# A change to a kernel

A Trainium2 kernel in raw Bass for eight cores. Each change is traced through the code before it is run; then its result is given, and at the end why.

## The inputs

The reference program's inputs, by name, type and shape, before any split over the cores:

~~~text
x: float32 [64, 64, 256]
ctx_2048: float32 [64, 64, 256]
L0_xattn_ln_w: float32 [256]
L0_xattn_ln_b: float32 [256]
L0_xattn_wq: float32 [2048, 256]
L0_xattn_wq_scale: float32 []
L0_xattn_q_in_scale: float32 [256]
L0_xattn_wqx: float32 [2048, 256]
L0_xattn_wqx_scale: float32 []
L0_xattn_qx_in_scale: float32 [256]
L0_xattn_wk: float32 [1024, 256]
L0_xattn_wk_scale: float32 []
L0_xattn_k_in_scale: float32 [256]
L0_xattn_wv: float32 [1024, 256]
L0_xattn_wv_scale: float32 []
L0_xattn_v_in_scale: float32 [256]
L0_xattn_w_kv_x: float32 [2048, 256]
L0_xattn_qln_w: float32 [128]
L0_xattn_qln_b: float32 [128]
L0_xattn_kln_w: float32 [128]
L0_xattn_kln_b: float32 [128]
L0_xattn_qxln_w: float32 [128]
L0_xattn_qxln_b: float32 [128]
L0_xattn_kxln_w: float32 [128]
L0_xattn_kxln_b: float32 [128]
L0_xattn_wproj: float32 [256, 4096]
L0_xattn_proj_w_scale: float32 []
L0_xattn_proj_in_scale: float32 []
L0_xattn_proj_smooth: float32 [4096]
L0_ffn_gate_w: float32 [8, 256]
L0_ffn_w1: float32 [8, 256, 176]
L0_ffn_w3: float32 [8, 256, 176]
L0_ffn_w2: float32 [8, 176, 256]
L0_ffn_sw1: float32 [256, 352]
L0_ffn_sw3: float32 [256, 352]
L0_ffn_sw2: float32 [352, 256]
~~~

## The kernel

This version passes the check below. Parts that the changes do not touch are left out, as marked.

~~~python
from contextlib import ExitStack
import concourse.bass as bass
from concourse import mybir
F32 = mybir.dt.float32
F16 = mybir.dt.float16
BF16 = mybir.dt.bfloat16
U16 = mybir.dt.uint16
ALU = mybir.AluOpType
ACT = mybir.ActivationFunctionType
AX = mybir.AxisListType
P = 128
H = 256
KC = H // P
NH, G = 16, 8
E, I, SI = 8, 176, 352
# ... lines 16 to 19 left out
BLK = 512
# ... lines 21 to 50 left out
def bass_xattn_moe(nc, x, cond, wqT, wkT, wvT, wqxT, wkvT, wprojT, w1T, w3T, w2, gateT, vecs, in_rows, out):
    es = ExitStack()
    with es:
        def sb(name, shape, dt=F32):
            return es.enter_context(nc.sbuf_tensor(name, shape, dt))
        def sem(name):
            return es.enter_context(nc.semaphore(name))
# ... lines 58 to 87 left out
        yln = sb("yln", [P, H])
        zln = sb("zln", [P, H])
        zT = sb("zT", [P, KC, P])
        condT = sb("condT", [P, KC, P])
        xs = sb("xs", [P, 4, KC, P], BF16)
        xm = sb("xm", [P, 4, KC, P], BF16)
        xq = sb("xq", [P, 4, KC, P], BF16)
        xp = sb("xp", [P, 4, 2, KC, P], F16)
        raw = sb("raw", [P, 2, 12, P])
        stats = sb("stats", [P, 2, 12, 6])
        st_a = sb("st_a", [P, 12])
        st_b = sb("st_b", [P, 12])
        minus_mean = sb("minus_mean", [P, 2, 12])
        shift = sb("shift", [P, 2, 12])
        rstd = sb("rstd", [P, 2, 12])
        qkT = sb("qkT", [P, 12, P])
        vals = sb("vals", [P, 4, BLK])
        smax = sb("smax", [P, 8])
        shifted = sb("shifted", [P, 8, 64])
        ex = sb("ex", [P, 8, 64])
# ... lines 108 to 114 stand in the diff
        x1 = sb("x1", [P, H])
        x1keep = sb("x1keep", [P, H])
        f_stat = sb("f_stat", [P, 6])
        f_mv = sb("f_mv", [P, 2])
        f_r = sb("f_r", [P, 1])
        xn = sb("xn", [P, H])
        xnT = sb("xnT", [P, 2, KC, P])
        g_col = sb("g_col", [P, 8])
        g_sh = sb("g_sh", [P, E])
        g_ex = sb("g_ex", [P, E])
        g_sc = sb("g_sc", [P, E])
        g_gt = sb("g_gt", [P, E, E])
        g_eq = sb("g_eq", [P, E, E])
        g_rank = sb("g_rank", [P, E])
        g_sel = sb("g_sel", [P, E])
        comb = sb("comb", [P, E])
        rest = sb("rest", [P, E])
        comb3 = sb("comb3", [P, 4, 32], BF16)
        combT = sb("combT", [P, P], BF16)
        combs = sb("combs", [P, 2 * NU, P])
        th = sb("th", [P, DEPTH, 2, P])
# ... lines 136 to 142 stand in the diff
        s_wkv = [sem(f"wkv_in{j}") for j in range(2)]
        s_wp = [sem(f"wproj_in{j}") for j in range(4)]
        s_up = sem("wup_in")
        s_rows = sem("scale_rows_in")
        const_step = sem("const_step")
        tab_step = sem("tab_step")
        pad_zeroed = sem("pad_zeroed")
        apart = sem("apart")
        x_in, c_in, r_in, out_sent = sem("x_in"), sem("cond_in"), sem("res_in"), sem("out_sent")
        z_transposed, c_transposed = sem("z_transposed"), sem("cond_transposed")
        proj_done, qk_transposed, scores_done = sem("proj_done"), sem("qk_transposed"), sem("scores_done")
        p_transposed, pv_done, o_done = sem("p_transposed"), sem("pv_done"), sem("o_done")
        xn_transposed, gate_done, comb_transposed = sem("xn_transposed"), sem("gate_done"), sem("comb_transposed")
        spread_done, up_done, down_done = sem("spread_done"), sem("up_done"), sem("down_done")
        zT_ready, condT_ready, raw_ready, v_ready = sem("zT_ready"), sem("condT_ready"), sem("raw_ready"), sem("v_ready")
        qkT_ready, exp_done, pT_ready, cat_scaled = sem("qkT_ready"), sem("exp_done"), sem("pT_ready"), sem("cat_scaled")
        xnT_ready, gexp_done, combT_ready = sem("xnT_ready"), sem("gate_exp_done"), sem("combT_ready")
        combs_ready, tanh_done = sem("combs_ready"), sem("tanh_done")
        first_in = sem("first_in")
        ln1_step, xqkv_step, xx_step = sem("ln1_step"), sem("xqkv_step"), sem("xx_step")
# ... lines 163 to 168 left out
        def by(per, t, k):
            return max(0, min(per * t + k, per * TILES))
        def has(t, j=0):
            return 0 <= 4 * t + j < QUADS
        def ffn(t):
            return 0 <= t < TILES
        def in_drain(f):
            return f >= TILES - 2
        def last_tile(f):
            return f == TILES - 1
        def ups(f, j, place):
            if not ffn(f):
                return ()
            return (UP_AT_LAST if last_tile(f) else UP_AT_DRAIN if in_drain(f) else UP_AT).get((j, place), ())
        def gates(f, j, place):
            if not ffn(f):
                return ()
            return (GATE_AT_LAST if last_tile(f) else GATE_AT_DRAIN if in_drain(f) else UP_AT).get((j, place), ())
        def tanhs(f, j, place):
            if not ffn(f):
                return ()
            return (TANH_AT_LAST if last_tile(f) else TANH_AT_DRAIN if in_drain(f) else UP_AT).get((j, place), ())
        def earlier(u):
            return u + DEPTH * ((NU - 1 - u) // DEPTH)
        def downs(f, j, place):
# ... lines 194 to 201 stand in the diff
            banks = (V_BANK, P_BANK[1], P_BANK[0], H_BANK) if last_tile(f) else (H_BANK, *P_BANK) if in_drain(f) else (H_BANK,)
            return bank[banks[u % len(banks)]]
        def run(eng, step):
            for j in (0, 1, 2, 3):
                step(-1, j)
            for t in range(TILES + 2):
                for j in range(4):
                    step(t, j)
        def spread_to(f, q, a, b):
            where = (T_BANK[0], S_BANK, T_BANK[1], T_BANK[0]) if last_tile(f) else (T_BANK[0], Y_BANK, T_BANK[0], T_BANK[0])
            return bank[where[q]][:, P * a:P * b]
        block = es.enter_context(nc.Block())
        @block.sync
        def _(sp):
            sp.dma_start(xin[:, :], x[0:P, :]).then_inc(x_in, 16)
            sp.dma_start(scale_rows[:, :, :], in_rows.rearrange("p (a n) -> p a n", a=4)).then_inc(s_rows, 16)
            sp.dma_start(vec[:, :], vecs).then_inc(s_vec, 16)
            def load_kv(h):
                for c0 in (512 * h, 1024 + 512 * h):
# ... lines 221 to 260 left out
        def _(pool):
            done = [0]
            def made(instruction):
                instruction.then_inc(const_step, 1)
                done[0] += 1
                pool.wait_ge(const_step, done[0])
# ... lines 267 to 277 left out
            made(pool.memset(minus_half[:, :], -0.5))
            load_attn(0, TK, wkT, 0, 512)
            load_attn(0, TQ, wqT, 0, 1024)
            def identity(m):
                made(pool.memset(m[:, :], 0.0))
                made(pool.affine_select(out=m[:, :], in_=m[:, :], compare_op=ALU.not_equal, fill=1.0, base=0,
                                        pattern=[[-1, P]], channel_multiplier=1))
            identity(ident)
            load_attn(0, TV, wvT, 0, 512)
            def expert_band(q):
                rows = expert_rows[32 * q:32 * q + 32, :]
                made(pool.affine_select(out=rows, in_=rows, compare_op=ALU.is_ge, fill=0.0, base=0,
                                        pattern=[[1, 2 * NU * P]], channel_multiplier=-I))
                made(pool.affine_select(out=rows, in_=rows, compare_op=ALU.is_ge, fill=0.0, base=I - 1,
                                        pattern=[[-1, 2 * NU * P]], channel_multiplier=I))
            def setup_later(t, j):
                if (t, j) == (-1, 0):
                    made(pool.memset(eps_head[:, :, :], P * EPS))
                if (t, j) == (-1, 1):
                    load_self(1)
# ... lines 298 to 305 stand in the diff
                if (t, j) == (0, 2):
                    load_proj(2)
                    load_proj(3)
                if (t, j) == (0, 3):
                    made(pool.memset(expert_rows[:, :], 1.0))
                    expert_band(0)
                if (t, j) == (1, 0):
                    pool.wait_ge(ln1_pow, by(4, t + 1, 2))
                    identity(ident16)
                    expert_band(1)
                if (t, j) == (1, 1):
                    pool.wait_ge(ln1_pow, by(4, t + 1, 4))
                    expert_band(2)
                if (t, j) == (1, 2):
                    made(pool.memset(tri[:, :, :], 1.0))
                    pool.wait_ge(p_ready, by(4, t, j))
                    made(pool.affine_select(out=tri[:, :, :], in_=tri[:, :, :], compare_op=ALU.is_ge, fill=0.0, base=-1,
                                            pattern=[[1, E], [-1, E]], channel_multiplier=0))
                    made(pool.memset(comb3[:, :, :], 0.0))
                    made(pool.memset(comb3[:, 0, E:NE], 0.5))
# ... lines 326 to 329 left out
            def step(t, j):
# ... lines 331 to 347 left out
                if has(t, j):
# ... lines 349 to 351 left out
                    t2, j2 = back(t, j, 2)
                    pool.wait_ge(xhat_ready, by(4, t2, j2 + 1))
                    pool.wait_ge(xhat_act, by(4, t2, j2 + 1))
# ... lines 355 to 379 left out
                t1, j1 = back(t, j, 1)
                if has(t1, j1):
                    pool.wait_ge(exp_done, by(4, t1, j1 + 1))
                    pool.wait_ge(soft_step, by(16, t1, 4 * j1 + 4))
                    t2, j2 = back(t, j, 2)
                    pool.wait_ge(p_transposed, by(4, t2, j2 + 1))
# ... lines 386 to 407 left out
        def _(act):
            act.wait_ge(const_step, 1)
            act.activation(g_ex[:, :], minus_half[:, 0:E], ACT.Exp)
            act.wait_ge(tab_step, 3)
            def step(t, j):
                b = j % 2
                t1, j1 = back(t, j, 1)
                t2, j2 = back(t, j, 2)
                cross1 = j1 >= 2
                def evac_T(blk):
                    ln = (V_KXLN if cross1 else V_KLN) if blk == 0 else (V_QXLN if cross1 else V_QLN)
                    act.wait_ge(qk_transposed, by(12, t1, 3 * j1 + blk + 1))
                    if blk == 0:
                        act.wait_ge(scores_done, by(4, t2, j2 + 1))
                    tb = T_BANK[blk % 2]
                    act.activation(qkT[:, 4 * blk:4 * blk + 4, :].rearrange("p a b -> p (a b)"), bank[tb][:, :],
                                   ACT.Identity, scale=ln_scale[:, (ln - V_QLN) // 2:(ln - V_QLN) // 2 + 1],
                                   bias=vec[:, ln + 1:ln + 2]).then_inc(qkT_ready, 1)
                def evac_raw(blk):
                    act.wait_ge(proj_done, by(16, t, 4 * j + blk + 1))
                    act.wait_ge(qk_transposed, by(12, t2, 3 * j2 + blk + 1))
                    act.activation(raw[:, b, 4 * blk:4 * blk + 4, :].rearrange("p a b -> p (a b)"),
                                   bank[P_BANK[blk % 2]][:, :], ACT.Copy).then_inc(raw_ready, 1)
                def evac_values():
# ... lines 432 to 438 stand in the diff
                    if q == 0:
                        act.wait_ge(act_ready, by(NU, t - 3, NU))
                    n = min(4, 2 * NU - 4 * q)
                    act.wait_ge(spread_done, by(NB, t - 2, q + 1))
                    act.activation(combs[:, 4 * q:4 * q + n, :].rearrange("p c n -> p (c n)"),
                                   spread_to(t - 2, q, 0, n), ACT.Copy).then_inc(combs_ready, 1)
# ... lines 445 to 456 stand in the diff
                    f = t - 2
                    for u in tanhs(f, j, place):
                        act.wait_ge(up_done, by(NU, f, u + 1))
                        if u >= DEPTH:
                            act.wait_ge(gated, by(14, f, 2 * (u - DEPTH) + 1))
                        else:
                            act.wait_ge(gated, by(14, f - 1, 2 * earlier(u) + 1))
                        act.activation(th[:, u % DEPTH, :, :].rearrange("p c n -> p (c n)"), up_bank(f, u)[:, 0:256], ACT.Tanh,
                                       scale=0.5).then_inc(tanh_done, 1)
                if has(t, j):
                    evac_raw(0)
                if has(t1, j1):
                    evac_T(0)
                if has(t, j):
                    evac_raw(1)
                if has(t1, j1):
                    evac_T(1)
                if has(t, j):
                    evac_raw(2)
                if has(t1, j1):
                    evac_T(2)
                if ffn(t - 2) and not last_tile(t - 2) and j == 1:
                    spread_out(1)
                tanh("early")
                if ffn(t - 1) and j == 3:
                    act.wait_ge(xn_transposed, by(1, t - 1, 1))
                    act.wait_ge(up_done, by(NU, t - 3, NU))
                    act.activation(xnT[:, (t - 1) % 2, :, :].rearrange("p c n -> p (c n)"), bank[T_BANK[0]][:, 0:H],
                                   ACT.Copy).then_inc(xnT_ready, 1)
# ... lines 486 to 495 stand in the diff
                    act.wait_ge(xqkv_step, by(8, t, 1))
                    for c in range(KC):
                        last = act.activation(zT[:, c, :], bank[T_BANK[0]][:, c * P:c * P + P], ACT.Identity,
                                              scale=vec[:, V_LNW + c:V_LNW + c + 1], bias=vec[:, V_LNB + c:V_LNB + c + 1])
                    last.then_inc(zT_ready, 1)
                if has(t) and j == 0:
                    act.wait_ge(c_transposed, by(1, t, 1))
                    act.wait_ge(proj_done, by(16, t - 1, 16))
                    act.activation(condT[:, :, :].rearrange("p c n -> p (c n)"), bank[T_BANK[0]][:, 0:H],
                                   ACT.Copy).then_inc(condT_ready, 1)
                if j == 0:
                    scale_cat(0)
# ... lines 508 to 514 stand in the diff
                    act.activation(ex[:, :, :], shifted[:, :, :], ACT.Exp, scale=SCALE).then_inc(exp_done, 1)
                if j > 0:
                    evac_values()
                if j > 0:
                    scale_cat(0)
                if last_tile(t - 2) and j == 0:
                    spread_out(0)
                    spread_out(1)
                    spread_out(2)
                tanh("mid")
                if ffn(t - 2) and not last_tile(t - 2) and j == 0:
                    spread_out(0)
                if j == 0:
                    evac_values()
                if ffn(t - 1) and j == 3:
                    act.wait_ge(gate_step, by(17, t - 1, 2))
                    act.activation(g_ex[:, :], g_sh[:, :], ACT.Exp).then_inc(gexp_done, 1)
                if ffn(t - 2) and not last_tile(t - 2) and j == 1:
# ... lines 533 to 545 stand in the diff
        def _(dve):
            dve.memset(w_up[:, :, :, FI:256 * NU], 0.0).then_inc(pad_zeroed, 1)
            dve.memset(w_down[96:128, 2 * NU - 1, :], 0.0).then_inc(pad_zeroed, 1)
            in_scales = vec[:, V_IN:V_IN + 8].rearrange("p (a c) -> p a c", c=KC)
            def peaks():
                dve.wait_ge(s_rows, 16)
                dve.tensor_reduce(in_peak[:, :], scale_rows[:, :, :], AX.X, ALU.max, apply_absolute_value=True).then_inc(tab_step, 1)
            def tables():
                dve.wait_ge(tab_step, 1)
                dve.tensor_scalar(in_peak[:, :], in_peak[:, :], 1e-30, None, ALU.max).then_inc(tab_step, 1)
                dve.wait_ge(s_vec, 16)
                dve.reciprocal(inv_in[:, :], vec[:, V_IN:V_IN + 8])
                dve.reciprocal(inv_smooth[:, :], vec[:, V_SMOOTH:V_SMOOTH + 32])
                dve.tensor_scalar(ln_scale[:, :], vec[:, V_QLN:V_QLN + 8:2], float(P) ** 0.5, None, ALU.mult)
                dve.tensor_tensor(out_scale[:, :], vec[:, V_PW:V_PW + 1], vec[:, V_PI:V_PI + 1], ALU.mult).then_inc(tab_step, 1)
                dve.wait_ge(tab_step, 3)
                dve.reciprocal(in_unit[:, :], in_peak[:, :])
                dve.tensor_tensor(sigma[:, :], in_peak[:, :], vec[:, V_WS:V_WS + 4], ALU.mult).then_inc(tab_step, 1)
                dve.wait_ge(tab_step, 4)
                dve.tensor_tensor(in_factor[:, :, :], in_scales, in_unit[:, :].unsqueeze(2).broadcast_to([P, 4, KC]), ALU.mult)
# ... lines 566 to 570 left out
                dve.wait_ge(const_step, 4)
# ... lines 572 to 617 left out
            def step(t, j):
                b = j % 2
                t1, j1 = back(t, j, 1)
                t2, j2 = back(t, j, 2)
                t3, j3 = back(t, j, 3)
# ... lines 623 to 626 left out
                if has(t3, j3):
                    t4, j4 = back(t, j, 4)
                    clip, binade, magic, push, pull = quantise(
                        quant_step, t3, cat[:, :, :].rearrange(flat), catm[:, :, :].rearrange(flat),
                        catq[:, :, :].rearrange(flat), 20, 5 * j3,
                        lambda: dve.wait_ge(o_done, by(4, t4, j4 + 1)))
                def head_stats(blk):
# ... lines 634 to 636 left out
                    if blk == 0:
                        dve.wait_ge(rstd_step, by(44, t2, 11 * j2 + 11))
# ... lines 639 to 650 left out
                def finish(f):
# ... lines 652 to 655 left out
                    dve.tensor_tensor(yout[:, :], bank[Y_BANK][:, 0:H], (x1 if last_tile(f) else x1keep)[:, :], ALU.add)\
# ... lines 657 to 662 left out
                sc = bank[S_BANK][:, :].rearrange("p (g t) -> p g t", t=64)
# ... lines 664 to 693 left out
                    whole = "p a b c -> p (a b c)"
                    xclip, xbinade, xmagic, xpush, xpull = quantise(
                        xqkv_step, t + 1, xs[:, 0:3].rearrange(whole), xm[:, 0:3].rearrange(whole),
                        xq[:, 0:3].rearrange(whole), 8, 1, nothing)
                if has(t) and j == 0:
                    xclip, xbinade, xmagic, xpush, xpull = quantise(
                        xx_step, t, xs[:, 3].rearrange(flat), xm[:, 3].rearrange(flat),
                        xq[:, 3].rearrange(flat), 8, 1, nothing)
                    xhi, xlo = split_input(xx_step, t, (TX,))
                yhi = ylo = nothing
                if has(t) and has(t + 1) and j == 3:
                    yhi, ylo = split_input(xqkv_step, t + 1, (TQ, TK, TV))
                due = ffn(t - 2) and j == 0
                def rank_greater():
                    if due:
                        dve.wait_ge(gate_step, by(17, t - 2, 5))
                        dve.tensor_tensor(g_gt[:, :, :], sc_f, sc_e, ALU.is_gt).then_inc(gate_step, 1)
                def rank_equal():
                    if due:
# ... lines 713 to 719 stand in the diff
                    if due:
                        dve.wait_ge(gate_step, by(17, t - 2, 8))
                        dve.tensor_tensor(g_gt[:, :, :], g_gt[:, :, :], g_eq[:, :, :], ALU.add).then_inc(gate_step, 1)
                def rank_sum():
                    if due:
                        dve.wait_ge(gate_step, by(17, t - 2, 9))
                        dve.tensor_reduce(g_rank[:, :], g_gt[:, :, :], AX.X, ALU.add).then_inc(gate_step, 1)
                def select():
                    if due:
                        dve.wait_ge(gate_step, by(17, t - 2, 10))
                        dve.scalar_tensor_tensor(g_sel[:, :], g_rank[:, :], 1.5, g_sc[:, :], ALU.is_lt,
                                                 ALU.mult).then_inc(gate_step, 1)
                def select_sum():
                    if due:
                        dve.wait_ge(gate_step, by(17, t - 2, 11))
                        dve.tensor_reduce(g_col[:, 3:4], g_sel[:, :], AX.X, ALU.add).then_inc(gate_step, 1)
                def select_inverse():
                    if due:
                        dve.wait_ge(gate_step, by(17, t - 2, 12))
# ... lines 739 to 743 left out
                def weights_high():
                    if due:
                        dve.wait_ge(gate_step, by(17, t - 2, 14))
                        dve.wait_ge(comb_transposed, by(1, t - 3, 1))
                        dve.tensor_copy(comb3[:, 0, 0:E], comb[:, :]).then_inc(gate_step, 1)
                def weights_rest():
                    if due:
                        dve.wait_ge(gate_step, by(17, t - 2, 15))
                        dve.tensor_tensor(rest[:, :], comb[:, :], comb3[:, 0, 0:E], ALU.subtract).then_inc(gate_step, 1)
                def weights_middle():
                    if due:
                        dve.wait_ge(gate_step, by(17, t - 2, 16))
                        dve.tensor_copy(comb3[:, 1, 0:E], rest[:, :]).then_inc(gate_step, 1)
                def weights_low():
                    if due:
                        dve.wait_ge(gate_step, by(17, t - 2, 17))
                        dve.tensor_tensor(comb3[:, 2, 0:E], rest[:, :], comb3[:, 1, 0:E], ALU.subtract).then_inc(comb3_ready, 1)
                rank_greater()
                rank_equal()
                if has(t3, j3):
                    dve.wait_ge(cat_scaled, by(8, t3, 2 * j3 + 2))
# ... lines 765 to 807 left out
                if has(t1, j1):
                    dve.wait_ge(scores_done, by(4, t1, j1 + 1))
                    dve.tensor_reduce(smax[:, :], sc, AX.X, ALU.max).then_inc(soft_step, 1)
                weights_middle()
                if has(t1, j1):
                    dve.wait_ge(soft_step, by(16, t1, 4 * j1 + 1))
                    dve.wait_ge(exp_done, by(4, t2, j2 + 1))
# ... lines 815 to 841 left out
                if has(t1, j1):
                    dve.wait_ge(exp_done, by(4, t1, j1 + 1))
                    dve.wait_ge(p_ready, by(4, t2, j2 + 1))
# ... lines 845 to 853 left out
                if has(t1, j1):
                    dve.wait_ge(soft_step, by(16, t1, 4 * j1 + 3))
# ... lines 856 to 878 left out
                if has(t3, j3):
                    dve.wait_ge(o_done, by(4, t3, j3 + 1))
                    if j3 == 0:
                        dve.wait_ge(r_in, by(16, t3, 16))
                    else:
                        dve.wait_ge(o_added, by(4, t3, j3))
                    if j3 == 3:
                        dve.wait_ge(x1_kept, by(1, t3 - 1, 1))
                    dst = x1 if j3 == 3 else xres
                    dve.scalar_tensor_tensor(dst[:, :], bank[S_BANK][:, 0:H], out_scale[:, :], xres[:, :],
# ... lines 889 to 898 left out
        def _(pe):
            pe.wait_ge(const_step, 3)
            def transposes(dst, src, n):
                for i in range(n):
                    last = nc.tensor.transpose(bank[dst][:, i * P:i * P + P], src(i), ident[:, :])
                return last
            def step(t, j):
                b = j % 2
                t1, j1 = back(t, j, 1)
                t2, j2 = back(t, j, 2)
                t3, j3 = back(t, j, 3)
                cross = j >= 2
                def transpose_qk(blk):
                    pe.wait_ge((xhat_ready, xhat_act, xhat_pool)[blk], by(4, t1, j1 + 1))
                    if blk == 0:
                        pe.wait_ge(qkT_ready, by(12, t2, 3 * j2 + 3))
                        if has(t + 1) and j == 3:
                            pe.wait_ge(zT_ready, by(1, t + 1, 1))
                        if ffn(t - 2) and j == 0:
                            pe.wait_ge(xnT_ready, by(1, t - 2, 1))
                        if ffn(t - 2) and j == 1:
                            pe.wait_ge(combs_ready, by(NB, t - 2, 1))
                        if ffn(t - 2) and j == 2:
                            pe.wait_ge(combs_ready, by(NB, t - 2, 3))
                        if ffn(t - 2) and j == 3:
                            pe.wait_ge(combs_ready, by(NB, t - 2, 4))
# ... lines 925 to 931 stand in the diff
                    by_head = tb[:, :].rearrange("p (g b h s) -> p g h b s", g=2, b=2, h=2)
                    for i in range(4):
                        dst = tb[:, i * P:i * P + P] if blk == 0 else by_head[:, i // 2, i % 2]
                        last = nc.tensor.transpose(dst, raw[:, 1 - b, 4 * blk + i, :], ident[:, :])
                    last.then_inc(qk_transposed, 1)
                def project(blk):
                    if blk == 0:
                        pe.wait_ge(raw_ready, by(12, t1, 3 * j1 + 3))
                        if j == 0 and t == 0:
                            pe.wait_ge(first_in, 8)
                        elif j == 0:
                            pe.wait_ge(xqkv_step, by(8, t, 8))
                        if j == 2:
                            pe.wait_ge(condT_ready, by(1, t, 1))
                        if t == 0 and cross:
                            pe.wait_ge(s_wkv[j - 2], 32)
                        elif t == 0:
                            pe.wait_ge(s_attn[j], 48)
                    elif blk == 1:
# ... lines 951 to 954 left out
                        if t == 0 and cross:
                            pe.wait_ge(s_attn[j], 16)
                        pe.wait_ge(v_ready, by(4, t1, j1 + 1))
                    else:
                        pe.wait_ge(raw_ready, by(12, t, 3 * j + blk - 1))
                    if (t, j, blk) == (0, 0, 3):
                        pe.wait_ge(first_in, 24)
                    dst = bank[P_BANK[blk % 2]][:, :]
                    if cross and blk in (0, 3):
                        c0 = (1024 if blk == 3 else 0) + 512 * (j % 2)
                        for c in range(KC):
                            last = nc.tensor.matmul(dst, condT[:, c, :], w_kv[:, c, c0:c0 + BLK],
                                                    start=(c == 0), stop=(c == KC - 1))
                    else:
                        h = j % 2
                        ty, c0 = {0: (TK, 512 * h), 3: (TV, 512 * h)}.get(blk, (TX if cross else TQ, 1024 * h + 512 * (blk - 1)))
                        at = QKV_AT[ty] + c0
                        for c in range(KC):
                            for part in range(2):
# ... lines 974 to 991 stand in the diff
                    if last_tile(fu):
                        pe.wait_ge(xnT_ready, by(1, fu, 1))
                        if u in (1, 2, 3):
                            pe.wait_ge(gated, by(14, fu - 1, (12, 10, 14)[u - 1]))
                        elif u > 3:
                            pe.wait_ge(gated, by(14, fu, 2 * (u - 3)))
                    elif u == 0:
                        pe.wait_ge(gate_step, by(17, fu, 2))
                    elif in_drain(fu) and u == 1:
                        pe.wait_ge(raw_ready, by(12, TILES - 1, 12))
                    elif in_drain(fu) and u == 2:
                        pe.wait_ge(v_ready, by(4, TILES - 1, 4))
                    else:
                        pe.wait_ge(gated, by(14, fu, 2 * (u - 2 if in_drain(fu) else u)))
                    for w in range(2):
                        for ch in range(2):
                            dst = up_bank(fu, u)[:, 256 * w + P * ch:256 * w + P * ch + P]
                            at = 256 * u + P * ch
                            for c in range(KC):
                                last = nc.tensor.matmul(dst, w_up[:, w, c, at:at + P], xnT[:, fu % 2, c, :],
                                                        start=(c == 0), stop=(c == KC - 1))
                    last.then_inc(up_done, 1)
                def down(fu, u):
                    pe.wait_ge(act_ready, by(NU, fu, u + 1))
                    if u == 0 and last_tile(fu):
                        pe.wait_ge(out_ready, by(1, fu - 1, 1))
                    elif u == 0:
                        pe.wait_ge(combs_ready, by(NB, fu, 2))
                    for ch in range(2):
                        last = nc.tensor.matmul(bank[Y_BANK][:, 0:H], act_ff[:, u % DEPTH, ch, :], w_down[:, 2 * u + ch, :],
                                                start=(u == 0 and ch == 0), stop=(u == NU - 1 and ch == 1))
                    last.then_inc(down_done, 1)
# ... lines 1024 to 1035 stand in the diff
                        pe.wait_ge(combs_ready, by(NB, t - 2, 1))
                        pe.wait_ge(qkT_ready, by(12, t1, 3 * j1 + 3))
                    elif q == 3:
                        pe.wait_ge(combs_ready, by(NB, t - 2, 1 if last_tile(t - 2) else 3))
                        pe.wait_ge(qkT_ready, by(12, t1, 3 * j1 + 3))
                        if has(t + 1):
                            pe.wait_ge(zT_ready, by(1, t + 1, 1))
                    for i in range(4 * q, min(4 * q + 4, 2 * NU)):
                        last = nc.tensor.matmul(spread_to(t - 2, q, i % 4, i % 4 + 1),
                                                expert_rows[:, P * i:P * i + P], combT[:, :], start=True, stop=True)
                    last.then_inc(spread_done, 1)
                def feed(place):
                    for u in ups(t - 2, j, place):
                        up(u)
                    for u in downs(t - 2, j, place):
                        down(t - 2, u)
                if (t, j) == (2, 1):
                    pe.wait_ge(s_wd, 32)
                if (t, j) == (1, 3):
# ... lines 1055 to 1061 stand in the diff
                if has(t1, j1):
                    transpose_qk(0)
                if has(t, j):
                    project(1)
                if has(t1, j1):
                    transpose_qk(1)
                if has(t, j):
                    project(2)
                if has(t1, j1):
                    transpose_qk(2)
                feed("early")
                if ffn(t - 1) and j == 3:
                    pe.wait_ge(ln2_step, by(3, t - 1, 3))
                    pe.wait_ge(combs_ready, by(NB, t - 2, NB))
                    pe.wait_ge(qkT_ready, by(12, t1, 3 * j1 + 3))
                    transposes(T_BANK[0], lambda i: xn[:, i * P:i * P + P], 2).then_inc(xn_transposed, 1)
                if has(t2, j2):
                    pe.wait_ge(p_ready, by(4, t2, j2 + 1))
                    pe.wait_ge(qkT_ready, by(12, t1, 3 * j1 + 2))
                    transposes(T_BANK[1], lambda i: probs[:, i, :], 4).then_inc(p_transposed, 1)
                if has(t1, j1):
                    pe.wait_ge(qkT_ready, by(12, t1, 3 * j1 + 3))
                    t4, j4 = back(t, j, 4)
# ... lines 1085 to 1093 stand in the diff
                    pe.wait_ge(qkT_ready, by(12, t1, 3 * j1 + 3))
                    transposes(T_BANK[0], lambda i: zln[:, i * P:i * P + P], 2).then_inc(z_transposed, 1)
                if has(t, j):
                    project(3)
                if has(t) and j == 0:
                    pe.wait_ge(c_in, by(16, t, 16))
                    pe.wait_ge(qkT_ready, by(12, t1, 3 * j1 + 3))
# ... lines 1101 to 1107 stand in the diff
                        pe.wait_ge(gated, by(14, t - 2, 14))
                    for c in range(KC):
                        end = nc.tensor.matmul(logits(t - 1), xnT[:, (t - 1) % 2, c, :], w_gate[:, c, :],
                                                start=(c == 0), stop=(c == KC - 1))
                    end.then_inc(gate_done, 1)
                if ffn(t - 2) and j == 3:
                    feed("end")
# ... lines 1115 to 1127 stand in the diff
                        pe.wait_ge(s_wp[j3], 16)
                    pe.wait_ge(soft_step, by(16, t1, 4 * j1 + 2))
                    for i in range(8):
                        last = nc.tensor.matmul(bank[S_BANK][:, 0:H], catq[:, i, :], w_proj[:, 8 * j3 + i, :],
                                                start=(i == 0), stop=(i == 7))
                    last.then_inc(o_done, 1)
                if ffn(t - 2) and j == 0:
                    spread(0)
                    spread(1)
                    if last_tile(t - 2):
                        spread(2)
# ... lines 1139 to 1146 stand in the diff
    import numpy as np
    import concourse.bacc as bacc
    from concourse.bass_utils import run_bass_kernel_spmd
    pre = "L0_xattn_"
    ff = "L0_ffn_"
    a = {k: np.asarray(v) for k, v in a.items()}
    def turned(w):
        return np.ascontiguousarray(w.T)
    def inner(w, s):
        return np.ascontiguousarray(np.concatenate([np.transpose(w, (1, 0, 2)).reshape(H, E * I), s], axis=1))
    def column(v):
        return v.reshape(-1, P).T
    def spread(v):
        return np.broadcast_to(v.reshape(1, 1), (P, 1))
    names = ["q_in_scale", "k_in_scale", "v_in_scale", "qx_in_scale", "ln_w", "ln_b", "qln_w", "qln_b", "kln_w", "kln_b",
             "qxln_w", "qxln_b", "kxln_w", "kxln_b", "proj_smooth"]
    scalars = ["wq_scale", "wk_scale", "wv_scale", "wqx_scale", "proj_w_scale", "proj_in_scale"]
    vecs = np.ascontiguousarray(np.concatenate([column(a[pre + n]) for n in names] + [spread(a[pre + n]) for n in scalars],
                                               axis=1))
# ... lines 1166 to 1184 left out
~~~

## The check

Each version is built for the chip and then run in the instruction-level simulator with its race detector on. The run must end, and the outputs must be finite and agree with the reference within bounds. A version can fail by a data race, a semaphore race, a deadlock, NaN or inf, wrong values, a read of memory that it has not written, or a refusal by the build. The simulator fills memory that was never written with NaN and refuses most reads of bytes that still belong to an earlier tile. The race detector takes semaphore waits and drains, with what follows from them, as order. Queue order serves between TensorE's matmuls and transposes, except in the row-tile case below; on another engine it does not order a compute instruction's write after an earlier compute instruction's read, whatever the distance. It also counts as data races, when nothing orders them, two engines on one PSUM bank and 32-partition quadrant, reads included; two matmuls from different row tiles of one tiling mode into one bank and quadrant; and two Pool instructions in which different Q7 cores both read or both write the same 16 partitions, the cores being counted from each operand's start partition. A wait on an engine's compute instruction covers its earlier compute instructions. Most reads of SBUF or PSUM bytes last written under another tensor's name are refused, padding included.

## Change 1, to the kernel above

~~~diff
--- before.py
+++ after.py
@@ -108,7 +108,7 @@
         rsum = sb("rsum", [P, 8])
         rinv = sb("rinv", [P, 8])
         probs = sb("probs", [P, 4, P])
-        pT = sb("pT", [P, 4, 2, P])
+        pT = sb("pT", [P, 4, P])
         cat = sb("cat", [P, 8, P], BF16)
         catm = sb("catm", [P, 8, P], BF16)
         catq = sb("catq", [P, 8, P], BF16)
@@ -136,7 +136,8 @@
         gu = sb("gu", [P, DEPTH, 2, P])
         act_ff = sb("act_ff", [P, DEPTH, 2, P])
         yout = sb("yout", [P, H])
-        bank = [es.enter_context(nc.psum_tensor(f"bank{i}", [P, 512], F32)) for i in range(8)]
+        banks = es.enter_context(nc.psum_tensor("bank", [P, 8, 512], F32))
+        bank = [banks[:, i, :] for i in range(8)]
         P_BANK, T_BANK, S_BANK, V_BANK, H_BANK, Y_BANK = (0, 1), (2, 3), 4, 5, 6, 7
         s_vec, s_wd, s_wg = sem("vec_in"), sem("wdown_in"), sem("wgate_in")
         s_attn = [sem(f"wattn_in{j}") for j in range(4)]
@@ -194,8 +195,9 @@
             if not ffn(f):
                 return ()
             return (DOWN_AT_LAST if last_tile(f) else DOWN_AT_DRAIN if in_drain(f) else DOWN_AT).get((j, place), ())
-        def values_bank(t, half):
-            return bank[Y_BANK if half and t < 2 else V_BANK]
+        VALUE_BANKS = (T_BANK[1], V_BANK)
+        def value_head(lc):
+            return banks[:, T_BANK[1]:V_BANK + 1:V_BANK - T_BANK[1], 64 * lc:64 * lc + 64]
         def logits(f):
             return bank[S_BANK][:, 0:E] if last_tile(f) else bank[H_BANK][:, 256:256 + E]
         def up_bank(f, u):
@@ -298,8 +300,6 @@
                 if (t, j) == (-1, 2):
                     load_attn(2, TX, wqxT, 0, 1024)
                     load_attn(3, TX, wqxT, 1024, 1024)
-                if (t, j) == (0, 0):
-                    made(pool.memset(pT[:, :, :, :], 0.0))
                 if (t, j) == (0, 1):
                     load_proj(0)
                     load_proj(1)
@@ -432,7 +432,7 @@
                     if not has(t, j):
                         return
                     act.wait_ge(proj_done, by(16, t, 4 * j + 4))
-                    act.wait_ge(pv_done, by(8, t - 1, 2 * j + 2))
+                    act.wait_ge(pv_done, by(4, t - 1, j + 1))
                     sc = sigma[:, TV:TV + 1] if j < 2 else 1.0
                     act.activation(vals[:, j, :], bank[P_BANK[1]][:, :], ACT.Copy, scale=sc).then_inc(v_ready, 1)
                 def spread_out(q):
@@ -445,12 +445,12 @@
                 def scale_cat(half):
                     if not has(t2, j2):
                         return
-                    act.wait_ge(pv_done, by(8, t2, 2 * j2 + half + 1))
+                    act.wait_ge(pv_done, by(4, t2, j2 + 1))
                     t3, j3 = back(t, j, 3)
                     act.wait_ge(quant_step, by(20, t3, 5 * j3 + 5))
                     for i in range(4):
                         lc = 4 * half + i
-                        last = act.activation(cat[:, lc, :], values_bank(t, half)[:, i * P:i * P + P], ACT.Copy,
+                        last = act.activation(cat[:, lc, :].rearrange("p (b s) -> p b s", b=2), value_head(lc), ACT.Copy,
                                               scale=inv_smooth[:, 8 * j2 + lc:8 * j2 + lc + 1])
                     last.then_inc(cat_scaled, 1)
                 def tanh(place):
@@ -486,10 +486,8 @@
                 if has(t2, j2):
                     act.wait_ge(p_transposed, by(4, t2, j2 + 1))
                     t3, j3 = back(t, j, 3)
-                    act.wait_ge(pv_done, by(8, t3, 2 * j3 + 2))
-                    tb = bank[T_BANK[1]][:, :].rearrange("p (g n) -> p g n", g=4)
-                    act.activation(pT[0:64, :, 0, :], tb[0:64], ACT.Copy)
-                    act.activation(pT[64:128, :, 1, :], tb[64:128], ACT.Copy).then_inc(pT_ready, 1)
+                    act.wait_ge(pv_done, by(4, t3, j3 + 1))
+                    act.activation(pT[:, :, :].rearrange("p g n -> p (g n)"), bank[T_BANK[1]][:, :], ACT.Copy).then_inc(pT_ready, 1)
                 if has(t + 1) and j == 2:
                     act.wait_ge(z_transposed, by(1, t + 1, 1))
                     act.wait_ge(xx_step, by(8, t, 1))
@@ -508,7 +506,7 @@
                 if ffn(t - 2) and j == 0:
                     act.wait_ge(comb_transposed, by(1, t - 2, 1))
                     act.wait_ge(spread_done, by(NB, t - 3, NB))
-                    act.activation(combT[:, :], bank[T_BANK[1]][:, 0:64].bitcast(BF16), ACT.Copy).then_inc(combT_ready, 1)
+                    act.activation(combT[:, :], bank[T_BANK[0]][:, 0:64].bitcast(BF16), ACT.Copy).then_inc(combT_ready, 1)
                 if has(t1, j1):
                     act.wait_ge(soft_step, by(16, t1, 4 * j1 + 2))
                     act.wait_ge(p_ready, by(4, t2, j2 + 1))
@@ -533,13 +531,13 @@
                     spread_out(2)
                 if ffn(t - 2) and j == (1 if last_tile(t - 2) else 2):
                     spread_out(3)
+                scale_cat(1)
                 if has(t, j):
                     act.wait_ge(rstd_step, by(44, t, 11 * j + 11))
                     for h in range(4, 8):
                         last = act.activation(raw[:, b, h, :], raw[:, b, h, :], ACT.Identity, scale=rstd[:, b, h:h + 1],
                                               bias=shift[:, b, h:h + 1])
                     last.then_inc(xhat_act, 1)
-                scale_cat(1)
                 tanh("late")
             run(act, step)
         @block.vector
@@ -713,7 +711,7 @@
                         dve.tensor_tensor(g_eq[:, :, :], sc_f, sc_e, ALU.is_equal).then_inc(gate_step, 1)
                 def rank_before():
                     if due:
-                        dve.wait_ge(const_step, 18)
+                        dve.wait_ge(const_step, 17)
                         dve.wait_ge(gate_step, by(17, t - 2, 7))
                         dve.tensor_tensor(g_eq[:, :, :], g_eq[:, :, :], tri[:, :, :], ALU.mult).then_inc(gate_step, 1)
                 def rank_ahead():
@@ -925,7 +923,7 @@
                         if has(t) and j == 1:
                             pe.wait_ge(condT_ready, by(1, t, 1))
                     elif blk == 1:
-                        pe.wait_ge(pT_ready, by(4, t3, j3 + 1))
+                        pe.wait_ge(cat_scaled, by(8, t3, 2 * j3 + 2))
                     else:
                         pe.wait_ge(qkT_ready, by(12, t1, 3 * j1 + 1))
                     tb = bank[T_BANK[blk % 2]]
@@ -974,18 +972,15 @@
                                 last = nc.tensor.matmul(dst, xp[:, ty, part, c, :], w_attn[:, c, at:at + BLK],
                                                         start=(c == 0 and part == 0), stop=(c == KC - 1 and part == 1))
                     last.then_inc(proj_done, 1)
-                def values(half):
-                    if half == 0:
-                        pe.wait_ge(pT_ready, by(4, t2, j2 + 1))
-                        pe.wait_ge(v_ready, by(4, t2, j2 + 1))
-                        pe.wait_ge(cat_scaled, by(8, t3, 2 * j3 + 2))
-                    else:
-                        pe.wait_ge(cat_scaled, by(8, t2, 2 * j2 + (0 if t < 2 else 1)))
-                    for i in range(2):
-                        g = 2 * half + i
-                        last = nc.tensor.matmul(values_bank(t, half)[:, 256 * i:256 * i + 256], vals[:, j2, g * P:g * P + P],
-                                                pT[:, g, :, :].rearrange("p b (h s) -> p h b s", h=2),
-                                                start=True, stop=True)
+                def values():
+                    pe.wait_ge(pT_ready, by(4, t2, j2 + 1))
+                    pe.wait_ge(v_ready, by(4, t2, j2 + 1))
+                    pe.wait_ge(cat_scaled, by(8, t3, 2 * j3 + 2))
+                    for g in range(4):
+                        for s in range(2):
+                            rows = slice(64 * s, 64 * s + 64)
+                            last = nc.tensor.matmul(bank[VALUE_BANKS[s]][:, P * g:P * g + P], vals[rows, j2, g * P:g * P + P],
+                                                    pT[rows, g, :], start=True, stop=True)
                     last.then_inc(pv_done, 1)
                 def up(u):
                     fu = t - 2
@@ -1024,12 +1019,6 @@
                 def spread(q):
                     if q == 0:
                         pe.wait_ge(combT_ready, by(1, t - 2, 1))
-                        pe.wait_ge(qkT_ready, by(12, t1, 3 * j1 + 3))
-                        pe.wait_ge(xnT_ready, by(1, t - 2, 1))
-                        if has(t):
-                            pe.wait_ge(condT_ready, by(1, t, 1))
-                    elif q == 1 and t == 2:
-                        pe.wait_ge(cat_scaled, by(8, 1, 4))
                     elif q == 1 and not last_tile(t - 2):
                         pe.wait_ge(out_ready, by(1, t - 3, 1))
                     elif q == 2 and not last_tile(t - 2):
@@ -1055,7 +1044,7 @@
                     pe.wait_ge(s_wg, 16)
                 if (t, j) == (2, 0):
                     pe.wait_ge(s_up, 32)
-                    pe.wait_ge(const_step, 18)
+                    pe.wait_ge(const_step, 17)
                     pe.wait_ge(pad_zeroed, 2)
                 if has(t, j):
                     project(0)
@@ -1085,9 +1074,10 @@
                     pe.wait_ge(o_added, by(4, t4, j4 + 1))
                     for g in range(4):
                         for bt in range(2):
-                            last = nc.tensor.matmul(bank[S_BANK][:, P * g + 64 * bt:P * g + 64 * bt + 64],
-                                                    qkT[:, 4 + 2 * g + bt, :],
-                                                    qkT[:, g, 64 * bt:64 * bt + 64], start=True, stop=True)
+                            for h in range(2):
+                                last = nc.tensor.matmul(bank[S_BANK][64 * h:64 * h + 64, P * g + 64 * bt:P * g + 64 * bt + 64],
+                                                        qkT[:, 4 + 2 * g + bt, 64 * h:64 * h + 64],
+                                                        qkT[:, g, 64 * bt:64 * bt + 64], start=True, stop=True)
                     last.then_inc(scores_done, 1)
                 if has(t + 1) and j == 2:
                     pe.wait_ge(ln1_step, by(6, t + 1, 6))
@@ -1101,7 +1091,7 @@
                     transposes(T_BANK[0], lambda i: cin[:, i * P:i * P + P], 2).then_inc(c_transposed, 1)
                 feed("fill")
                 if has(t2, j2):
-                    values(0)
+                    values()
                 if ffn(t - 1) and j == 3:
                     pe.wait_ge(xnT_ready, by(1, t - 1, 1))
                     if not last_tile(t - 1):
@@ -1115,13 +1105,14 @@
                 feed("mid")
                 if ffn(t - 2) and j == 0:
                     pe.wait_ge(comb3_ready, by(1, t - 2, 1))
-                    pe.wait_ge(pT_ready, by(4, t2, j2 + 1))
-                    nc.tensor.transpose(bank[T_BANK[1]][:, 0:64].bitcast(BF16), comb3[:, :, :].rearrange("p a b -> p (a b)"),
+                    pe.wait_ge(qkT_ready, by(12, t1, 3 * j1 + 3))
+                    pe.wait_ge(xnT_ready, by(1, t - 2, 1))
+                    if has(t):
+                        pe.wait_ge(condT_ready, by(1, t, 1))
+                    nc.tensor.transpose(bank[T_BANK[0]][:, 0:64].bitcast(BF16), comb3[:, :, :].rearrange("p a b -> p (a b)"),
                                         ident16[:, :]).then_inc(comb_transposed, 1)
                 if ffn(t - 2) and not last_tile(t - 2) and j == 1:
                     spread(2)
-                if has(t2, j2) and j == 3:
-                    values(1)
                 if has(t3, j3):
                     pe.wait_ge(quant_step, by(20, t3, 5 * j3 + 5))
                     if t3 == 0:
@@ -1139,8 +1130,6 @@
                         down(t - 3, NU - 1)
                 if ffn(t - 2) and j == (1 if last_tile(t - 2) else 2):
                     spread(3)
-                if has(t2, j2) and j != 3:
-                    values(1)
                 feed("late")
             run(pe, step)
 def kernel(**a):
~~~

### Trace

1. Hunks in order.
   - `pT` shrinks from `[P,4,2,P]` to `[P,4,P]`.
   - Eight PSUM tensors become one `[P,8,512]`, with `bank[i]` as views.
   - `values_bank` goes. `VALUE_BANKS=(3,5)` and `value_head(lc)` arrive, the latter reading banks 3 and 5.
   - Pool's `pT` memset goes.
   - `pv_done` counts 4 per tile, not 8 (`evac_values`, `scale_cat`, the `pT` evacuation).
   - `scale_cat` reads both banks per head.
   - `pT` is evacuated by one activation.
   - `combT` comes from bank 2, not 3.
   - `scale_cat(1)` moves before the `xhat_act` work.
   - `const_step` 18 becomes 17, twice.
   - `transpose_qk(1)` waits on `cat_scaled` instead of `pT_ready`.
   - `values()` becomes eight K=64 matmuls.
   - `spread(0)` and `spread(1)` lose waits, and the comb transpose gains them.
   - Scores split into 64-partition halves.
   - `values()` has one call site instead of two.

2. PSUM allocation: 8 × 512 × 4 = 16384 bytes per partition, exactly 16 KiB. Each `bank[i]` covers 2 KiB, so every matmul output stays in one bank. `up_bank` assigns a local `banks`, while `value_head` uses the enclosing one, so there is no clash. The slice `3:6:2` selects banks 3 and 5. Closed.

3. Is the layout of values right? `probs` for group g has rows (h,s) and columns (b,t). Its transpose puts (b,t) on partitions and (h,s) on columns. Rows 0–63 of `pT` and `vals` are b=0, and their product goes to bank 3, columns 128g+64h+s. Rows 64–127 are b=1 and go to bank 5. Head lc=2g+h is read at 64·lc = 128g+64h from both banks, as (b,s), into `cat[:, lc, :]` viewed `p (b s)`. For lc=7: g=3, h=1, columns 448–511. The old version gave the same sums, adding zeros. Closed, values equal.

4. Are the row tiles legal? The s=0 tile starts at partition 0 and the s=1 tile at 64, for both operands. The outputs go to banks 3 and 5, so two row tiles never meet in one bank. The PSUM page of the Trainium skill forbids exactly that meeting. The `start=True` matmuls clear bits only, and no group stays open. Closed.

5. Scores: for each h, lhsT columns 64h..64h+63 give output partitions 64h..64h+63. These are the same products as before. Both halves use all 128 rows, so they differ as column tiles on disjoint partitions. A `start=True` on quadrants 2–3 does not disturb quadrants 0–1. Closed.

6. Is `pT` fully written? The single activation writes all 128 × 512 elements before `pT_ready`, so the memset is not needed. Its WAR wait is `pv_done >= 4*t3+j3+1`, the previous quad's values. The increment sits on the last matmul and covers the earlier ones.

7. `const_step`: the printed `made` calls are `minus_half` 1, `ident` 2–3, `eps_head` 4, `pT` 5, `expert_rows` and band 0 6–8, `ident16` 9–10, bands 1 and 2 11–14, `tri` 15–16, `comb3` 17–18. Without `pT` the last is 17. The earlier waits of 1, 3 and 4 precede the removed one. Closed.

8. Comb transpose in bank 2 at (t,0). Earlier users are qk blocks 0 and 2, read by `qkT_ready` 3·j1+3; xn, read by `xnT_ready(t-2)`; and cin, read by `condT_ready(t)`. All three are waited on. The old spreads were covered at (t-1,3) by `combs_ready` NB. `spread(0)` then waits `combT_ready`, after ACT has read bank 2. Is there a cycle? ACT issues condT before `scale_cat(0)`, and PE issues cin before `values()`. ACT reaches combT after `scale_cat(0)`, whose `pv_done` comes before PE's comb transpose. No cycle.

9. `spread(1)` into bank 7 at t=2: values no longer use bank 7, and `by(1,-1,1)` is 0. Closed.

10. `scale_cat(1)` moved earlier: it waits on the same `pv_done` and `quant_step` numbers that `scale_cat(0)` has already met, so it cannot block anew. Closed.

11. Bank 3 reuse, first trips. Step (0,2): `values()` for quad (0,0) writes banks 3 and 5, and ACT's `scale_cat(1)` brings `cat_scaled` to 2. Step (0,3): t3=(0,0), and `transpose_qk(1)` waits `cat_scaled >= 2` before writing bank 3. Step (2,1): t3=(1,2), wait 8+6=14, which is the preceding step's reads. The probability transposes follow in queue order and are protected by this wait. Closed for steps with `has(t1, j1)`.

12. What protects bank 3 once `transpose_qk` is no longer called? At (TILES,0), t2=(TILES-1,2): `values()` writes bank 3, and `scale_cat(0)` and `scale_cat(1)` read it. At (TILES,1), t1=(TILES,0) does not exist, so `transpose_qk(1)` and its new wait are skipped. But t2=(TILES-1,3) exists, so PE runs `transposes(T_BANK[1], ...)` into bank 3. Its waits are `p_ready >= 4*TILES` and `qkT_ready`, capped at 12·TILES. Neither is `cat_scaled`.

13. Does `p_ready` imply the reads are over? The last quad's probabilities need `exp_done` from ACT at (TILES,0). With j=0, ACT runs `scale_cat(0)`, combT, exp, tanh "mid", `spread_out(0)`, `scale_cat(1)`. Exp therefore completes before `scale_cat(1)` has read heads 4–7 from banks 3 and 5. DVE waits for that `cat_scaled` value (8·(TILES-1)+6) only at its own step (TILES,1). PE's waits at (TILES,0) after values are `comb3_ready`, `quant_step` for (TILES-1,1), `combT_ready` and `out_ready`. None lies after `scale_cat(1)`.

14. Could `feed("early")` at (TILES,1) order it? A `down(…,0)` there would wait `combs_ready` 2, which ACT gives after `scale_cat(1)`. A late enough `gated` wait would also do. The tables `UP_AT_DRAIN`, `TANH_AT_DRAIN` and `DOWN_AT_DRAIN` are left out, so this protection can be neither shown nor excluded. The old code did not need it: bank 3 then held only the probability and comb transposes, read before `pT_ready` and `combT_ready`.

15. Bank 5 in the last tile: `up_bank` uses it at t=TILES+1. PE has by then waited `quant_step` 20·TILES at (TILES,2), and DVE forms that after `cat_scaled` 8·TILES. `spread(2)` of the last tile writes bank 3 in the same period and is covered likewise.

16. Weighing: layout, counts, tile legality and the steady state all close. The riskiest access is PE's write of bank 3 at (TILES,1) against ACT's `scale_cat(1)` read of (TILES,0). The printed waits leave it unordered, and only an unseen feed placement could close it. Two engines on one bank and quadrant would be reported as a data race. The forecast is that race, with considerable doubt because of the hidden tables.

Verdict before the run: it fails with a data race (chance of passing: 45 in 100).

### Result

The version failed with a data race.

~~~text
PsumBankConflict: PSUM bank conflict (core 0): PE WRITE(bank) and the earlier Activation READ(bank) both use PSUM bank 3, partitions 0-31, and nothing orders them: the earlier instruction is Activation instruction #373 and engine PE is only synchronized with Activation instructions through #367.
Prior Instruction I-1597 : ACT Activation out=[dt.bfloat16@cat_set+896:[[1024, 128], [1, 128]]] in=[dt.float32@bank_set+1984:[[4096, 128], [1024, 2], [1, 64]], 0, dt.float32@inv_smooth_set+23:[[32, 128], [1, 1]], 0] func=ActivationFunctionType.Copy  update:S[cat_scaled]++1
Current Instruction I-4689 :  PE Matmult wait:S[qkT_ready]>=48 out=[dt.float32@bank_set+1536:[[4096, 128], [1, 128]]] in=[dt.float32@ident_set:[[128, 128], [1, 128]], dt.float32@probs_set:[[512, 128], [1, 128]]] start_tensor_calc=True stop_tensor_calc=True is_transpose=True tile_size=(128, 128) tile_position=(0, 0) 
~~~

## Trying a fix

Steps 12 and 13 found this. PE's wait `qkT_ready>=48` gives TILES = 4, so the transpose of `probs` at (4,1) writes bank 3. Instruction #373 is `scale_cat(1)` of quad (3,2), head 7: `inv_smooth_set+23` and `bank_set+1984` match. The write itself needs `cat_scaled` 30.

~~~diff
--- before.py
+++ after.py
@@ -1068,4 +1068,5 @@
                     pe.wait_ge(p_ready, by(4, t2, j2 + 1))
                     pe.wait_ge(qkT_ready, by(12, t1, 3 * j1 + 2))
+                    pe.wait_ge(cat_scaled, by(8, t3, 2 * j3 + 2))
                     transposes(T_BANK[1], lambda i: probs[:, i, :], 4).then_inc(p_transposed, 1)
                 if has(t1, j1):
~~~

At (4,1) t3 is quad (3,2), so the new wait asks for 24 + 6 = 30, the count that its `scale_cat(1)` brings. ACT reaches it from values already issued at (4,0), so a cycle is unlikely, although the left-out feed tables could hide one. In earlier steps `transpose_qk(1)` has already met the same count. Banks 3 and 5 of the last tile follow `quant_step` 80. A second hidden fault is the remaining risk. Chance of passing: 88 in 100.

The patched version passed the check.

The run confirms that bank 3 at (4,1) was the only fault the check still reported; the patched version was not run on a chip. The patch cures the fault. Where `transpose_qk(1)` runs, its wait already gives the same count, so the overlap given up is that of (4,1): the probability transposes no longer run beside `scale_cat(1)`. No printed line shows another place to mend. The doubt about a cycle rested on left-out feed tables; the run ended.

## Why change 1 failed

By the check's text and the PSUM page of the Trainium skill, two engines on one bank and quadrant need an order. Before the change bank 3 held no values, and `pT_ready` and `combT_ready` implied at (4,1) that its earlier reads were over. On a chip an overlap raises `PSUM_COLLISION` with wrong reads, and an early write could replace unread values (not run).

The trace in hindsight. Steps 12 and 13 decided it, and what they conclude holds. One statement is false in step 13: PE's waits after values "are `comb3_ready`, `quant_step`" and two more. The printed code also has `qkT_ready` 48, `xnT_ready` and `soft_step` 62 there; none follows `scale_cat(1)`, so the finding stands. Step 14 rested on the left-out drain tables; the result settles that no feed supplied the order. Its last sentence is false where it says that bank 3 "held only the probability and comb transposes": in the old code `transpose_qk(1)` and the last tile's `spread(2)` wrote it too. At (4,1) this changes nothing, since `pT_ready` also covers the earlier `evac_T(1)` and that `spread(2)` comes later. Step 1 is loose as well: the comb transpose gains the waits of `spread(0)`, but not the `cat_scaled` wait that `spread(1)` loses. Its last item is false: the old code called `values` at three places, `values(0)` once and `values(1)` twice, and the change leaves one. Step 8 leaves out an earlier user of bank 2, the transposes of `zln`; `transpose_qk(0)` at (t-1,3) waits for their read by `zT_ready`, so the step's conclusion stands. The patched version passes with the count of 17 from step 7 in place.

To carry over. When a PSUM bank gains a new reader and its protecting wait sits in a conditionally called helper, check every other writer of that bank in the drain steps, where the helper is skipped but the writer still runs.
